# A change to a kernel

A Trainium2 kernel in raw Bass. Each change is traced through the code before it is run; then its result is given, and at the end why.

## The inputs

From the reference program:

~~~python
kernel_name = 'mk_gps_d1_gnn_r32_877eb1'
~~~

The reference program's inputs, by name, type and shape:

~~~text
x: float32 [625, 768]
src: int32 [10625]
dst: int32 [10625]
L0_gnn_W1s: float32 [768, 768]
L0_gnn_b1s: float32 [768]
L0_gnn_W1d: float32 [768, 768]
L0_gnn_b1d: float32 [768]
L0_gnn_attn1: float32 [8, 96]
L0_gnn_ln1_w: float32 [768]
L0_gnn_ln1_b: float32 [768]
L0_gnn_Wos: float32 [768, 768]
L0_gnn_bos: float32 [768]
L0_gnn_Wod: float32 [768, 768]
L0_gnn_bod: float32 [768]
L0_gnn_attno: float32 [1, 768]
L0_gnn_lno_w: float32 [768]
L0_gnn_lno_b: float32 [768]
L0_mix_qkv_w: float32 [2304, 768]
L0_mix_qkv_b: float32 [2304]
L0_mix_proj_w: float32 [768, 768]
L0_mix_proj_b: float32 [768]
L0_mix_proj_mat: float32 [256, 64]
L0_ffn_gate_weight: float32 [8, 768]
L0_ffn_gate_bias: float32 [8]
L0_ffn_w1: float32 [8, 512, 768]
L0_ffn_w2: float32 [8, 768, 512]
L0_ffn_w3: float32 [8, 512, 768]
L0_ffn_sw1: float32 [512, 768]
L0_ffn_sw2: float32 [768, 512]
L0_ffn_sw3: float32 [512, 768]
~~~

## The kernel

This version passes the check below. Parts that the changes do not touch are left out, as marked.

~~~python
from contextlib import ExitStack
import concourse.bass as bass
from concourse import mybir
ACT = mybir.ActivationFunctionType
ALU = mybir.AluOpType
AX = mybir.AxisListType
F32 = mybir.dt.float32
F32R = mybir.dt.float32r
F16 = mybir.dt.float16
I32 = mybir.dt.int32
N = 625
P = 125
T = N // P
D = 768
KC = D // 128
HALF = D // 2
TP = 626
# ... lines 18 to 21 left out
HEADS1 = 8
DX = D + HEADS1
MH = 12
MD = 64
MF = 256
EXPERTS = 9
INTER = 512
# ... lines 29 to 32 left out
PIECE = 1536
def build(nc, x, src, dst, W1s, b1s, W1d, b1d, attn1, ln1_w, ln1_b, Wos, bos, Wod, bod, attno, lno_w,
          lno_b, qkv_wT, qk_bcols, v_brow, proj_wT, proj_b, proj_matT, gate_wT, gate_bias, moe_w, out):
    ctx = ExitStack()
    with ctx:
        def sem(name):
            return ctx.enter_context(nc.semaphore(name))
        def sb(name, shape, dt, stack=ctx):
            return stack.enter_context(nc.sbuf_tensor(name, shape, dt))
        def zone(tensors):
            with ExitStack() as here:
                return [sb(name, shape, dt, here) for name, shape, dt in tensors]
        def dram(name, shape):
            return nc.dram_tensor(name, shape, F32, kind="Internal").ap()
        WL = [DX, D + 1]
        table_src = [dram(f"table_src{l}", (N, WL[l])) for l in range(2)]
        table_dst = [dram(f"table_dst{l}", (N, WL[l])) for l in range(2)]
        HL = [HEADS1, 1]
        dense_logits = [dram(f"dense_logits{l}", (N * N, HL[l])) for l in range(2)]
        ident = sb("ident", [128, 128], F32)
# ... lines 53 to 63 left out
        stats = sb("stats", [P, T, 2, 6], F32)
        mv = sb("mv", [P, T, 2], F32)
        std = sb("std", [P, T], F32)
        rstd = sb("rstd", [P, T], F32)
        eps_ln = sb("eps_ln", [128, 1], F32)
# ... lines 69 to 71 left out
        mix_rden = sb("mix_rden", [P, T, MH], F32)
# ... lines 73 to 84 left out
        counts, rows = zone([("counts", [P, T, N], F32), ("rows", [P, 4, D], F32)])
        (hid,) = zone([("hid", [128, 2, IC, TP], F32R)])
        sb("zone_d", [128, T * N + 4 * D], F32)
        fs = sb("fs", [P, T, DX], F32)
        (wraw8,) = zone([("wraw8", [128, KC, HALF], F32)])
        xt = sb("xt", [128, T * D], F32)
        xt_v = xt[:, 0:KC * N].rearrange("p (k n) -> p k n", k=KC)
        x2 = xt[0:P, :].rearrange("p (t d) -> p t d", t=T)
        (at,) = zone([("at", [128, 2, KC, TP], F32R)])
        mix_qt, mix_kt, mix_v, mix_kp, mix_kv = zone([
# ... lines 95 to 101 stand in the diff
            ("wraw0", [128, KC, HALF], F32), ("wraw1", [128, KC, HALF], F32), ("fd_stage", [P, T, DX], F32)])
# ... lines 103 to 111 stand in the diff
            ("wp8", [128, 2, KC, HALF], F32R), ("wp9", [128, 2, KC, HALF], F32R)])
        wp, wraw = [wp0, wp1] * 4 + [wp8, wp9], [wraw0, wraw1] * 4 + [wraw8, wraw9]
        _, neg, elu_o_t, elu_m_t = zone([
            ("under_neg", [P, 6 * KC * HALF + T * DX], F32), ("neg", [P, N], F32),
            ("elu_o", [P, D], F32), ("elu_m", [P, D], F32)])
        dl2, dpt2, elu_o2, elu_m2 = zone([
            ("dl2", [P, T, N], F32), ("dpt2", [P, 4 * N], F32), ("elu_o2", [P, D], F32), ("elu_m2", [P, D], F32)])
        _, gnn, _, xf = zone([
            ("under_gnn", [P, 2 * G * DX], F32), ("gnn", [P, T, D], F32),
            ("under_xf", [P, 6 * 6 * INTER - 2 * G * DX - 2 * T * D], F32), ("xf", [P, T, D], F32)])
        (we,) = zone([("we", [128, 6, 6 * INTER], F32R)])
        _, eraw, silu = zone([("under_we", [128, 6 * 6 * INTER], F32), ("eraw", [128, 3, PIECE], F32),
                              ("silu", [128, 2, TP], F32)])
# ... lines 125 to 136 stand in the diff
        tables_written = sem("tables_written")
        pool_turn = sem("pool_turn")
        neg_ready, filled = sem("neg_ready"), sem("filled")
        gathered = [[sem(f"gathered{l}_{j}") for j in range(G)] for l in range(2)]
        ext_ready, z_ready, relu_ready = sem("ext_ready"), sem("z_ready"), sem("relu_ready")
# ... lines 142 to 145 left out
        dl_loaded = [[sem(f"dl_loaded{l}_{i}") for i in range((2, T)[l])] for l in range(2)]
# ... lines 147 to 149 left out
        pt_full = [sem(f"pt_full{l}") for l in range(2)]
        pt_copied = [sem(f"pt_copied{l}") for l in range(2)]
# ... lines 152 to 155 left out
        out_ready = [sem(f"out_ready{l}") for l in range(2)]
        mixc_loaded = sem("mixc_loaded")
        mixw_loaded = [sem(f"mixw_loaded{i}") for i in range(2)]
        mix_full, mix_used = sem("mix_full"), sem("mix_used")
# ... lines 160 to 166 stand in the diff
        e_hi, e_lo = sem("e_hi"), sem("e_lo")
        up_full, silu_done, hid_f, hid_hi, hid_lo = (sem(n) for n in
            ("up_full", "silu_done", "hid_f", "hid_hi", "hid_lo"))
        down_full, down_used = sem("down_full"), sem("down_used")
        out_stored = sem("out_stored")
        step = sem("step")
# ... lines 173 to 184 stand in the diff
        PT_SLOTS = 4
        AGG_LAG, COPY_LAG, NORM_LAG, ELU_LAG, OUT_LAG = 2, (3, 0), (4, 2), (5, 2), (6, 2)
        def row(v):
# ... lines 188 to 194 stand in the diff
                sp.dma_start(rows[:, slot, :], row(v)).then_inc(rows_loaded[name], 16)
            def load_half(q):
# ... lines 197 to 199 left out
                sp.dma_start(wraw[q][:, :, :], w.rearrange("(k p) n -> p k n", p=128)
                             [:, :, h * HALF:(h + 1) * HALF]).then_inc(raw_loaded[q % 2], 16)
# ... lines 202 to 207 left out
            sp.dma_start(gate_b[:, :], gate_bias.rearrange("(a d) -> a d", a=1).to_broadcast([P, 8])).then_inc(small_loaded, 16)
            sp.dma_start(gate_w_raw[:, :, :], gate_wT.rearrange("(k p) n -> p k n", p=128)).then_inc(small_loaded, 16)
            def fill(l, cs):
                for c in cs:
                    sp.dma_start(cell_rows[l][c].rearrange("p (h s) -> p h s", s=N),
                                 neg[:, :].unsqueeze(1).to_broadcast([P, HL[l], N])).then_inc(filled, 16)
            load_half(2)
            sp.wait_ge(neg_ready, 1)
            fill(0, (0,))
            load_half(3)
# ... lines 218 to 229 stand in the diff
                if l == 0:
                    sp.wait_ge(hot_used, ET)
                for c in range(T):
# ... lines 233 to 235 left out
                    if c >= 2:
                        sp.wait_ge(exp_ready[l], (c - 1) * HL[l])
                    sp.dma_start(dl1[c % 2][:, :], cell_rows[l][c]).then_inc(dl_loaded[l][c % 2], 16)
            store_tables(0)
            load_rows(0, ln1_w, 'ln1')
# ... lines 241 to 263 stand in the diff
                    sp.dma_start(mix_w[:, r % 2, :, s * 128:(s + 1) * 128], qkv_pairs[r][:, :, s, :]).then_inc(mixw_loaded[r % 2], 16)
# ... lines 265 to 271 stand in the diff
                sp.dma_start(eraw[:, q % 3, :], moe_w[bass.ds(e, 1) if not isinstance(e, int) else slice(e, e + 1), q, :, :]
                             .rearrange("a p n -> (a p) n")).then_inc(eraw_loaded[q % 3], 16)
# ... lines 274 to 283 left out
            sp.dma_start(out.rearrange("(t p) d -> p t d", p=P), x2).then_inc(out_stored, 16)
            sp.wait_ge(out_stored, 16)
        @block.gpsimd
        def _(pool):
            pool.memset(ident[:, :], 0.0).then_inc(const_ready, 1)
            pool.wait_ge(const_ready, 1)
            pool.affine_select(out=ident[:, :], in_=ident[:, :], compare_op=ALU.not_equal, fill=1.0, base=0,
                               pattern=[[-1, 128]], channel_multiplier=1).then_inc(const_ready, 1)
            pool.iota(iota_i[:, :], pattern=[[1, TP]], base=0, channel_multiplier=0).then_inc(const_ready, 1)
# ... lines 293 to 299 stand in the diff
                    pool.indirect_dma_start(
                        out=ring_s[:, j, 0:WL[l]], out_offset=None, in_=table_src[l],
# ... lines 302 to 305 left out
                def scatter(j):
                    pool.indirect_dma_start(
                        out=dense_logits[l], out_offset=bass.IndirectOffsetOnAxis(ap=idx_cur[:, j, 2:3], axis=0),
                        in_=logits[:, j, 0:HL[l]], in_offset=None).then_inc(scattered[l], 16)
# ... lines 310 to 329 left out
            pool.wait_ge(prep_done, 2)
            edges(1)
        @block.scalar
        def _(act):
            ticks = [0]
            def after(ins):
# ... lines 336 to 351 stand in the diff
                    if q >= 2:
# ... lines 353 to 361 stand in the diff
                one = slice(t, t + 1) if first else bass.ds(t, 1)
                if not first:
                    act.wait_ge(hot_used, t - G + 1)
                act.activation(hot_d[:, j, :], iota_h[0:P, :], ACT.Square, scale=0.25,
                               bias=dst_bias[:, one]).then_inc(hot_square, 1)
                act.wait_ge(hot_square, t + 1)
                act.activation(hot_d[:, j, :], hot_d[:, j, :], ACT.Relu, scale=-16.0, bias=1.0).then_inc(hot_d_ready, 1)
                act.wait_ge(z_ready, t + 1)
                act.activation(ring_s[:, j, 0:D], ring_s[:, j, 0:D], ACT.Relu, scale=0.8).then_inc(relu_ready, 1)
# ... lines 371 to 376 left out
            for c in range(T):
                act.copy(counts[:, c, 0:512], ps[0:P, c, :])
# ... lines 379 to 390 stand in the diff
                        act.wait_ge(max_ready[l], c + 1)
                    if l == 0:
                        if c >= 2:
                            act.wait_ge(pt_full[l], u - 2 * H + 1)
                        o, i = dl1[2 + c % 2][:, h, :], dl1[c % 2][:, :].rearrange("p (s h) -> p h s", h=H)[:, h, :]
                    else:
                        o = i = dl2[:, c, :]
                    act.activation(o, i, ACT.Exp, bias=mxv[:, c, h:h + 1]).then_inc(exp_ready[l], 1)
# ... lines 399 to 405 stand in the diff
                    if 0 <= v < H * T:
                        act.wait_ge(pt_full[l], v + 1)
# ... lines 408 to 410 left out
                        act.copy(pt[:, m * N:(m + 1) * N], pt_psum(v)).then_inc(pt_copied[l], 1)
                    c, rest = divmod(u - ELU_LAG[l] + 1, H)
                    if rest == 0 and 1 <= c <= T:
                        elu_m = (elu_m_t, elu_m2)[l][:, :]
# ... lines 415 to 437 stand in the diff
                    last = act.activation(dstt[:, m, c0:c1], ps[:, b, 0:c1 - c0], ACT.Identity,
                                          bias=qk_bias[:, which * KC + r:which * KC + r + 1])
                elif kind == "v":
# ... lines 441 to 446 left out
                elif kind == "qp":
                    c0, c1 = MIX_COLS[i % 2]
                    last = features(mix_qp[:, h, i // 2, c0:c1], ps[:, b, 0:c1 - c0])
                elif kind == "kv":
                    last = act.copy(mix_kv[:, h, :, :], ps[:, b, 0:2 * (MD + 1)].rearrange("p (m d) -> p m d", m=2))
# ... lines 452 to 465 stand in the diff
            def split_hi(e, qs):
                for q in qs:
                    act.wait_ge(eraw_loaded[q % 3], 32 * e + 16 * (q // 3 + 1))
                    m, h = q // 2, q % 2
                    act.copy(we[:, 2 * m, h * PIECE:(h + 1) * PIECE], eraw[:, q % 3, :]).then_inc(e_hi, 1)
            def expert(e, first):
# ... lines 472 to 477 left out
                for j in range(IC):
# ... lines 479 to 483 left out
                    act.activation(silu[:, j % 2, 314:TP], ps[:, a + 1, 0:312], ACT.Silu).then_inc(silu_done, 1)
                    act.wait_ge(hid_f, IC * e + j + 1)
                    act.copy(hid[:, 0, j, :], silu[:, j % 2, :]).then_inc(hid_hi, 1)
# ... lines 487 to 490 left out
        def _(dve):
            ticks = [0]
            def after(ins):
# ... lines 494 to 534 stand in the diff
                    dve.tensor_tensor(wp[q][:, 1, :, :], wraw[q][:, :, :], wp[q][:, 0, :, :].bitcast(F32),
                                      ALU.subtract).then_inc(w_lo, 1)
            def products_out(q, dest, bias_row, name, attention=False, tiles=range(T)):
                h = q % 2
                dve.wait_ge(rows_loaded[name], 48 if name == "gat1" else 32 if name == "gat2" else 16)
                for t in tiles:
                    u = 5 * q + t
                    dve.wait_ge(mm_full, u + 1)
                    dve.tensor_tensor(dest[:, t, h * HALF:(h + 1) * HALF], ps[0:P, u % 4, 0:HALF],
                                      rows[:, bias_row, h * HALF:(h + 1) * HALF], ALU.add).then_inc(mm_used, 1)
                    if attention:
                        dve.wait_ge(mm_used, u + 1)
# ... lines 547 to 557 left out
            dve.wait_ge(idx_loaded, 32)
            dve.wait_ge(const_ready, 3)
# ... lines 560 to 566 left out
            after(dve.memset(cw[:, :, 8:9], 1.0))
            after(dve.scalar_tensor_tensor(out=idx_all[:, :, 2], in0=dst_f[:, :], scalar=float(N), in1=src_f[:, :],
# ... lines 569 to 578 stand in the diff
            weights_lo([3])
            products_out(2, fd_stage, 1, "gat1", attention=True)
            products_out(3, fd_stage, 1, "gat1", attention=True)
            def edges_first():
                DH = D // HEADS1
                dve.wait_ge(prep_done, 1)
# ... lines 585 to 612 left out
            def edges_second():
# ... lines 614 to 616 left out
                def tile(i, j, first, base):
# ... lines 618 to 626 left out
                    dve.scalar_tensor_tensor(out=ring_d[:, j, 0:D], in0=ring_s[:, j, 0:D], scalar=0.0, in1=rows[:, 2, :],
                                             op0=ALU.max, op1=ALU.mult, accum_out=relu_dot[:, j:j + 1]).then_inc(step, 1)
                    dve.wait_ge(step, n + 2)
                    dve.tensor_tensor(logits[:, j, 0:1], relu_dot[:, j:j + 1], ring_s[:, j, D:D + 1], ALU.add).then_inc(edge_done[1], 1)
# ... lines 631 to 636 left out
                def divide():
                    dve.wait_ge(mix_used, len(MIX_STEPS))
# ... lines 639 to 647 stand in the diff
                    if n == DIV_AT:
                        divide()
# ... lines 650 to 656 stand in the diff
                for u in range(3 * G - DIV_AT - TR_AT - 2, 2 * T):
# ... lines 658 to 674 stand in the diff
                elu_o, elu_m = (elu_o_t[:, :], elu_m_t[:, :]) if l == 0 else (elu_o2[:, :], elu_m2[:, :])
                def maxima(c, h0, h1):
# ... lines 677 to 680 left out
                def negate(c):
                    dve.tensor_scalar(mxv[:, c, 0:H], mxv[:, c, 0:H], -1.0, None, ALU.mult).then_inc(max_ready[l], 1)
# ... lines 683 to 690 left out
                if l == 1:
                    for c in range(1, T):
                        after(maxima(c, 0, 1))
# ... lines 694 to 700 stand in the diff
                        if c + 1 < T and 1 <= h <= 4:
# ... lines 702 to 705 left out
                    if l == 1 and u == 0:
                        dve.memset(at[:, :, :, N:TP].bitcast(F32), 0.0)
                        dve.wait_ge(xagain_loaded, 16)
                        dve.wait_ge(mm_used, 50)
# ... lines 710 to 713 left out
                    c, rest = divmod(u - NORM_LAG[l] + 1, H)
# ... lines 715 to 737 left out
                    c, rest = divmod(u - OUT_LAG[l] + 1, H)
                    if rest == 0 and 1 <= c <= T:
# ... lines 740 to 742 left out
                        if l == 0:
                            last = dve.scalar_tensor_tensor(out=dest[:, c, :], in0=elu_m, scalar=-1.0, in1=elu_o,
                                                            op0=ALU.add, op1=ALU.add)
# ... lines 746 to 777 stand in the diff
            weights_lo([7])
            products_out(6, fd_stage, 1, "gat2", attention=True)
            products_out(7, fd_stage, 1, "gat2", attention=True)
            dve.memset(mix_v[:, :, :, :, MD:MD + 1], 1.0).then_inc(prep_done, 1)
            edges_second()
            dve.wait_ge(rows_loaded["ln2"], 32)
# ... lines 784 to 791 stand in the diff
                    m, h = q // 2, q % 2
                    part = slice(h * PIECE, (h + 1) * PIECE)
                    dve.tensor_tensor(we[:, 2 * m + 1, part], eraw[:, q % 3, :], we[:, 2 * m, part].bitcast(F32),
                                      ALU.subtract).then_inc(e_lo, 1)
# ... lines 796 to 852 left out
        def _(pe):
            def mm3(o, lt, r, start, stop):
# ... lines 855 to 873 stand in the diff
                    for k in range(KC):
                        last = mm3(ps[0:P, u % 4, 0:HALF],
                                   lambda s: at[:, s, k, t * P:(t + 1) * P],
# ... lines 877 to 887 stand in the diff
            pe.wait_ge(hot_d_ready, 1)
            cbanks = [(c, 0, 0, 512) for c in range(T)] + [(5 if c < 4 else 6, c * 113 if c < 4 else 0, 512, N) for c in range(T)]
# ... lines 890 to 900 left out
            with pe.Fori(1, NG) as i:
                for j in range(G):
# ... lines 903 to 921 stand in the diff
                        pe.wait_ge(probs_ready[l], u + 1)
                        if u >= 2:
                            pe.wait_ge(pt_copied[l], u - 1)
# ... lines 925 to 927 left out
                        last.then_inc(pt_full[l], 1)
                    v = u - AGG_LAG
                    if v >= 0:
                        c, h = divmod(v, H)
                        m = v % PT_SLOTS
                        pe.wait_ge(pt_copied[l], v + 1)
                        if h == 0 and c >= 2:
                            pe.wait_ge(elu_min[l], c - 1)
                        for part in range(1 if H > 1 else 2):
                            w = DH if H > 1 else HALF
                            col = h * DH + part * HALF
                            o = ps[0:P, 4 + 2 * (c % 2) + col // HALF, col % HALF:col % HALF + w]
                            for s in range(T):
                                last = pe.matmul(o, pt[:, m * N + s * P:m * N + (s + 1) * P], fs[:, s, col:col + w],
# ... lines 942 to 956 stand in the diff
            def emptied(kind, r, h):
                pe.wait_ge(mix_used, mix_count(kind, r, h))
            for n, (kind, r, h, i) in enumerate(MIX_STEPS):
# ... lines 960 to 995 left out
                else:
                    emptied("qp", r, h)
                    emptied("kv", r, h)
                    for t in range(T):
                        for f in range(2):
# ... lines 1001 to 1025 stand in the diff
            w2v = [we[:, 4 + s, :].rearrange("p (k d) -> p k d", d=D) for s in range(2)]
            def expert(e, first):
# ... lines 1028 to 1069 left out
MIX_STEPS = mixer_steps()
# ... lines 1071 to 1073 left out
def mix_bank(n):
    kind, _, h, _ = MIX_STEPS[n]
# ... lines 1076 to 1122 left out
~~~

## The check

Each version is built for the chip and then run in the instruction-level simulator with its race detector on. The run must end, and the outputs must be finite and agree with the reference within bounds. A version can fail by a data race, a semaphore race, a deadlock, NaN or inf, wrong values, a read of memory that it has not written, or a refusal by the build. The simulator fills memory that was never written with NaN and refuses most reads of bytes that still belong to an earlier tile.

## Change 1, to the kernel above

~~~diff
--- before.py
+++ after.py
@@ -95,7 +95,7 @@
             ("mix_qt", [128, 2, N], F32), ("mix_kt", [128, 2, N], F32), ("mix_v", [P, 2, T, 2, MD + 1], F32),
             ("mix_kp", [P, 2, T, MF], F32), ("mix_kv", [128, 2, 2, MD + 1], F32)])
         dl1 = zone([("dl_a", [P, N * 8], F32), ("dl_b", [P, N * 8], F32), ("de_a", [P, 8, N], F32),
-                    ("de_b", [P, 8, N], F32), ("dpt", [P, 40 * P], F32)])
+                    ("de_b", [P, 8, N], F32), ("under_raw", [P, 2 * KC * TP - 5000 + 1], F32), ("dpt", [P, 4 * N], F32)])
         sb("zone_a", [128, 2 * KC * TP], F32)
         wp0, wp1, wraw0, wraw1, fd_stage = zone([
             ("wp0", [128, 2, KC, HALF], F32R), ("wp1", [128, 2, KC, HALF], F32R),
@@ -103,9 +103,9 @@
         ring_s, ring_d, hot_s, hot_d = zone([
             ("ring_s", [P, G, DX], F32), ("ring_d", [P, G, DX], F32),
             ("hot_s", [P, G, TP], F16), ("hot_d", [P, G, TP], F16)])
-        _, mix_w, mix_out, pmt, v_row, mix_qp = zone([
+        _, mix_w, pmt, v_row, mix_out, mix_qp = zone([
             ("under_ring", [P, 2 * G * DX], F32), ("mix_w", [128, 2, KC, 3 * 128], F32),
-            ("mix_out", [P, T, MH, MD + 1], F32), ("pmt", [128, MF], F32), ("v_row", [1, D], F32),
+            ("pmt", [128, MF], F32), ("v_row", [1, D], F32), ("mix_out", [P, T, MH, MD + 1], F32),
             ("mix_qp", [128, 2, 2, N], F32)])
         _, wraw9, wp8, wp9 = zone([
             ("under_ring2", [P, 2 * G * DX], F32), ("wraw9", [128, KC, HALF], F32),
@@ -125,12 +125,13 @@
         sb("zone_c", [128, 6 * 6 * INTER + 3 * PIECE + 2 * TP - T * D], F32)
         b1 = sb("b1", [P, T, D], F32)
         ps = ctx.enter_context(nc.psum_tensor("ps", [128, 8, 512], F32))
-        x_loaded, idx_loaded, const_ready, prep_done = (sem(n) for n in
-            ("x_loaded", "idx_loaded", "const_ready", "prep_done"))
+        x_loaded = [sem(f"x_loaded{t}") for t in range(T)]
+        idx_loaded, const_ready, prep_done = (sem(n) for n in
+            ("idx_loaded", "const_ready", "prep_done"))
         small_loaded = sem("small_loaded")
         rows_loaded = {name: sem("rows_" + name) for name in ("gat1", "ln1", "attn2", "gat2", "ln2", "proj")}
         ln_var, ln_std, ln_done = sem("ln_var"), sem("ln_std"), sem("ln_done")
-        tr_full, tr_hi, tr_lo, xt_copied = sem("tr_full"), sem("tr_hi"), sem("tr_lo"), sem("xt_copied")
+        tr_full, tr_hi, tr_lo = sem("tr_full"), sem("tr_hi"), sem("tr_lo")
         raw_loaded = [sem(f"raw_loaded{i}") for i in range(2)]
         w_hi, w_lo = sem("w_hi"), sem("w_lo")
         mm_full, mm_used = sem("mm_full"), sem("mm_used")
@@ -160,7 +161,6 @@
         mixr_done = sem("mixr_done")
         mixo_done = sem("mixo_done")
         xagain_loaded, xagain_used = sem("xagain_loaded"), sem("xagain_used")
-        xf_ready, xf_full, xf_hi, xf_lo = sem("xf_ready"), sem("xf_full"), sem("xf_hi"), sem("xf_lo")
         gate_full, gate_exp, gate_done = sem("gate_full"), sem("gate_exp"), sem("gate_done")
         gw_hi, gw_lo = sem("gw_hi"), sem("gw_lo")
         eraw_loaded = [sem(f"eraw_loaded{i}") for i in range(3)]
@@ -173,12 +173,14 @@
         astep = sem("astep")
         def pt_psum(u):
             return ps[0:P, 2 * (u % 2):2 * (u % 2) + 2, :].rearrange("p a b -> p (a b)")[:, 512 - 4 * P:512 + P]
-        def xf_psum(c):
-            return (ps[:, 2 * (c % 2):2 * (c % 2) + 2, :].rearrange("p a b -> p (a b)")[:, 512 - 4 * P:512 + 2 * P]
+        def tr_psum(n, t):
+            b = (0 if n in (1, 3) else 4) + 2 * (t % 2)
+            return (ps[:, b:b + 2, :].rearrange("p a b -> p (a b)")[:, 512 - 4 * P:512 + 2 * P]
                     .rearrange("p (k n) -> p k n", k=KC))
+        def ln_count(n, t):
+            return n * T + t + 1 if n < 2 else 2 * T + 2 * t + (n - 2) + 1
         block = ctx.enter_context(nc.Block())
-        TR = KC
-        MM = 10
+        TABLES = 16 * 2 * T
         cell_rows = [dense_logits[l].rearrange("(t p s) h -> t p (s h)", t=T, p=P) for l in range(2)]
         weights = [W1s, W1d, Wos, Wod, proj_wT]
         half_of = [(w, h) for w in weights for h in range(2)]
@@ -188,7 +190,8 @@
             return v.rearrange("(a d) -> a d", a=1).to_broadcast([P, D])
         @block.sync
         def _(sp):
-            sp.dma_start(b1[:, :, :], x.rearrange("(t p) d -> p t d", p=P)).then_inc(x_loaded, 16)
+            for t in range(T):
+                sp.dma_start(b1[:, t, :], x[t * P:(t + 1) * P, :]).then_inc(x_loaded[t], 16)
             sp.dma_start(src_i[:, :], src.rearrange("(p t) -> p t", p=P)).then_inc(idx_loaded, 16)
             sp.dma_start(dst_i[:, :], dst.rearrange("(p t) -> p t", p=P)).then_inc(idx_loaded, 16)
             def load_rows(slot, v, name):
@@ -218,12 +221,11 @@
             fill(0, range(1, T))
             fill(1, range(T))
             def store_tables(l):
-                sp.wait_ge(mm_used, 20 * l + 10)
-                sp.wait_ge(ext_ready, 2 * T * l + T)
-                sp.dma_start(table_src[l].rearrange("(t p) d -> p t d", p=P), fs[:, :, 0:WL[l]]).then_inc(tables_written, 16)
-                sp.wait_ge(mm_used, 20 * l + 20)
-                sp.wait_ge(ext_ready, 2 * T * l + 2 * T)
-                sp.dma_start(table_dst[l].rearrange("(t p) d -> p t d", p=P), fd_stage[:, :, 0:WL[l]]).then_inc(tables_written, 16)
+                for n, (table, rows_of) in enumerate(((table_src[l], fs), (table_dst[l], fd_stage))):
+                    for t in range(T):
+                        sp.wait_ge(mm_used, 20 * l + 10 * n + 5 + t + 1)
+                        sp.wait_ge(ext_ready, (2 * l + n) * T + t + 1)
+                        sp.dma_start(table[t * P:(t + 1) * P, :], rows_of[:, t, 0:WL[l]]).then_inc(tables_written, 16)
             def load_logits(l):
                 sp.wait_ge(scattered[l], 16 * ET)
                 sp.wait_ge(edge_done[l], ET)
@@ -241,23 +243,25 @@
             load_rows(1, ln1_b, 'ln1')
             load_logits(0)
             load_rows(2, attno, 'attn2')
-            sp.wait_ge(ln_done, 2)
-            load_rows(0, bos, 'gat2')
-            load_rows(1, bod, 'gat2')
+            def load_gat2():
+                sp.wait_ge(ln_done, 2 * T)
+                load_rows(0, bos, 'gat2')
+                load_rows(1, bod, 'gat2')
+            sp.wait_ge(pt_full[0], 4 * HEADS1)
             for q in range(4, 8):
-                if q == 4:
-                    sp.wait_ge(out_ready[0], T)
                 load_half(q)
+                if q == 5:
+                    load_gat2()
             store_tables(1)
-            load_rows(0, lno_w, 'ln2')
-            load_rows(1, lno_b, 'ln2')
-            load_rows(3, proj_b, 'proj')
-            sp.wait_ge(tables_written, 64)
             sp.dma_start(pmt[0:MD, :], proj_matT).then_inc(mixc_loaded, 16)
             sp.dma_start(pmt[MD:128, :], proj_matT).then_inc(mixc_loaded, 16)
             sp.dma_start(v_row[:, :], v_brow).then_inc(mixc_loaded, 16)
             qkv_pairs = qkv_wT.rearrange("(k p) (s r m) -> r p k s m", p=128, s=3, m=128)
             for r in range(KC):
+                if r == 2:
+                    load_rows(0, lno_w, 'ln2')
+                    load_rows(1, lno_b, 'ln2')
+                    load_rows(3, proj_b, 'proj')
                 if r >= 2:
                     sp.wait_ge(mix_full, mix_count("v", r - 2, 0))
                 for s in range(3):
@@ -265,7 +269,7 @@
             sp.wait_ge(mix_full, mix_count("v", KC - 1, 0))
             load_half(8)
             load_half(9)
-            sp.wait_ge(tr_full, 3 * TR)
+            sp.wait_ge(tr_full, 3 * T)
             sp.dma_start(b1[:, :, :], x.rearrange("(t p) d -> p t d", p=P)).then_inc(xagain_loaded, 16)
             load_logits(1)
             def load_piece(e, q):
@@ -293,7 +297,7 @@
             pool.memset(eps_ln[:, :], LN_EPS).then_inc(const_ready, 1)
             pool.memset(neg[:, :], NEG).then_inc(neg_ready, 1)
             def edges(l):
-                pool.wait_ge(tables_written, 32 * (l + 1))
+                pool.wait_ge(tables_written, TABLES * (l + 1))
                 pool.wait_ge(prep_done, 1)
                 pool.wait_ge(filled, 160)
                 def gather(j):
@@ -336,16 +340,15 @@
                 ticks[0] += 1
                 ins.then_inc(astep, 1)
                 act.wait_ge(astep, ticks[0])
-            def ln_sqrt(n, ts=slice(0, T)):
-                act.wait_ge(ln_var, n + 1)
-                act.activation(std[:, ts], mv[:, ts, 1], ACT.Sqrt, bias=eps_ln[0:P, :]).then_inc(ln_std, 1)
-            def transposed_hi(n, keep=False):
-                for k in range(KC):
-                    u = n * TR + k
-                    a = 4 + 2 * (u % 2)
-                    act.wait_ge(tr_full, u + 1)
-                    act.copy(at[:, 0, k, 0:4 * P], ps[:, a, 0:4 * P])
-                    act.copy(at[:, 0, k, 4 * P:N], ps[:, a + 1, 0:P]).then_inc(tr_hi, 1)
+            def ln_sqrt(n, t):
+                act.wait_ge(ln_var, ln_count(n, t))
+                act.activation(std[:, t:t + 1], mv[:, t, 1:2], ACT.Sqrt, bias=eps_ln[0:P, :]).then_inc(ln_std, 1)
+            def transposed_hi(n, t):
+                cols = slice(t * P, (t + 1) * P)
+                act.wait_ge(tr_full, n * T + t + 1)
+                if n == 0:
+                    act.copy(xt_v[:, :, cols], tr_psum(n, t))
+                act.copy(at[:, 0, :, cols], tr_psum(n, t)).then_inc(tr_hi, 1)
             def weights_hi(qs):
                 for q in qs:
                     act.wait_ge(raw_loaded[q % 2], 16 * (q // 2 + 1))
@@ -353,9 +356,14 @@
                         act.wait_ge(mm_full, 5 * (q - 1))
                     act.copy(wp[q][:, 0, :, :], wraw[q][:, :, :]).then_inc(w_hi, 1)
             act.wait_ge(const_ready, 4)
-            ln_sqrt(0)
-            weights_hi([0, 1])
-            transposed_hi(0)
+            for t in range(T + 2):
+                if t < T:
+                    ln_sqrt(0, t)
+                if t == T:
+                    weights_hi([0])
+                if t >= 2:
+                    transposed_hi(0, t - 2)
+            weights_hi([1])
             weights_hi([2, 3])
             act.wait_ge(prep_done, 1)
             def relu(t, j, first=False):
@@ -379,12 +387,9 @@
                 b, o = (5, c * 113) if c < 4 else (6, 0)
                 last = act.copy(counts[:, c, 512:N], ps[0:P, b, o:o + 113])
             last.then_inc(counts_ready, 1)
-            def xf_transposed_hi(c):
-                act.wait_ge(xf_full, c + 1)
-                act.copy(at[:, 0, :, c * P:(c + 1) * P], xf_psum(c)).then_inc(xf_hi, 1)
             def dense(l):
                 H = HL[l]
-                pt = dl1[4] if l == 0 else dpt2
+                pt = dl1[5] if l == 0 else dpt2
                 def exps(u):
                     c, h = divmod(u, H)
                     if h == 0:
@@ -399,7 +404,7 @@
                 if l == 1:
                     for u in range(T):
                         exps(u)
-                for u in range(H * T + OUT_LAG[l]):
+                for u in range(H * T + OUT_LAG[l] + (2 if l == 0 else 0)):
                     if l == 0 and u < H * T:
                         exps(u)
                     v = u - COPY_LAG[l]
@@ -415,23 +420,30 @@
                         act.wait_ge(elu_min[l], c)
                         act.activation(elu_m, elu_m, ACT.Exp).then_inc(elu_exp[l], 1)
                         if l == 1:
-                            ln_sqrt(2 + 2 * (c - 1), slice(c - 1, c))
+                            ln_sqrt(2, c - 1)
                             if c >= 3:
-                                xf_transposed_hi(c - 3)
-                            ln_sqrt(3 + 2 * (c - 1), slice(c - 1, c))
+                                transposed_hi(3, c - 3)
+                            ln_sqrt(3, c - 1)
+                        elif c == T:
+                            transposed_hi(1, 0)
+                            transposed_hi(1, 1)
+                    c, rest = divmod(u - OUT_LAG[l], H)
+                    if l == 0 and rest == 0 and 1 <= c <= T:
+                        ln_sqrt(1, c - 1)
             dense(0)
-            ln_sqrt(1)
-            weights_hi([4, 5])
-            transposed_hi(1)
-            weights_hi([6, 7])
+            weights_hi([4])
+            for t in range(2, T):
+                transposed_hi(1, t)
+            weights_hi([5, 6, 7])
             act.wait_ge(edge_done[1], 1)
-            act.wait_ge(tables_written, 64)
             def features(o, src):
                 after(act.activation(o, src, ACT.Relu, scale=1.0 / 16))
                 return act.activation(o, o, ACT.Copy, bias=1e-3)
             for n, (kind, r, h, i) in enumerate(MIX_STEPS):
                 act.wait_ge(mix_full, n + 1)
                 b, m = mix_bank(n), r % 2
+                if (kind, r, h, i) == ("qp", 0, 0, 0):
+                    act.wait_ge(tables_written, 2 * TABLES)
                 if kind in ("q", "k"):
                     which, dstt = (0, mix_qt) if kind == "q" else (1, mix_kt)
                     c0, c1 = MIX_COLS[i]
@@ -452,14 +464,15 @@
                 else:
                     last = act.copy(mix_out[:, :, 2 * r + h, :], ps[0:P, b, 0:T * (MD + 1)].rearrange("p (t d) -> p t d", t=T))
                 last.then_inc(mix_used, 1)
-            act.wait_ge(mixo_done, 1)
+            act.wait_ge(mixo_done, T)
             weights_hi([8, 9])
-            transposed_hi(2)
+            for t in range(T):
+                transposed_hi(2, t)
             act.wait_ge(small_loaded, 48)
             act.copy(gate_w_hi[:, :, :], gate_w_raw[:, :, :]).then_inc(gw_hi, 1)
             dense(1)
-            xf_transposed_hi(3)
-            xf_transposed_hi(4)
+            transposed_hi(3, 3)
+            transposed_hi(3, 4)
             act.wait_ge(gate_full, 1)
             act.activation(gate_s[:, :, :], ps[0:P, 7, 0:T * 8].rearrange("p (t e) -> p t e", t=T), ACT.Exp,
                            scale=-1.0).then_inc(gate_exp, 1)
@@ -494,41 +507,25 @@
                 ticks[0] += 1
                 ins.then_inc(step, 1)
                 dve.wait_ge(step, ticks[0])
-            def layer_norm(n, srct, dstt, wb=False):
-                for t in range(T):
-                    for h in range(2):
-                        last = dve.bn_stats(stats[:, t, h, :], srct[:, t, h * HALF:(h + 1) * HALF])
+            def ln_stats(t, src):
+                for h in range(2):
+                    last = dve.bn_stats(stats[:, t, h, :], src[:, h * HALF:(h + 1) * HALF])
                 after(last)
-                for t in range(T):
-                    last = dve.bn_aggr(mv[:, t, :], stats[:, t, :, :].rearrange("p a b -> p (a b)"))
-                last.then_inc(ln_var, 1)
-                dve.wait_ge(ln_std, n + 1)
-                after(dve.reciprocal(rstd[:, :], std[:, :]))
-                if wb:
-                    for s, op0, op1 in ((0, ALU.subtract, ALU.mult), (1, ALU.mult, ALU.add)):
-                        for t in range(T):
-                            last = dve.scalar_tensor_tensor(
-                                out=dstt[:, t, :], in0=(srct, dstt)[s][:, t, :],
-                                scalar=(mv[:, t, 0:1], rstd[:, t:t + 1])[s], in1=rows[:, s, :], op0=op0, op1=op1)
-                        if s == 0:
-                            after(last)
-                else:
-                    for t in range(T):
-                        last = dve.tensor_scalar(dstt[:, t, :], srct[:, t, :], mv[:, t, 0:1], rstd[:, t:t + 1],
-                                                 ALU.subtract, ALU.mult)
-                last.then_inc(ln_done, 1)
-                dve.wait_ge(ln_done, n + 1)
-            def transposed_lo(n):
-                for k in range(KC):
-                    u = n * TR + k
-                    a = 4 + 2 * (u % 2)
-                    dve.wait_ge(tr_hi, u + 1)
-                    if n == 0:
-                        dve.tensor_copy(xt_v[:, k, 0:4 * P], ps[:, a, 0:4 * P])
-                        dve.tensor_copy(xt_v[:, k, 4 * P:N], ps[:, a + 1, 0:P])
-                    dve.tensor_tensor(at[:, 1, k, 0:4 * P], ps[:, a, 0:4 * P], at[:, 0, k, 0:4 * P].bitcast(F32), ALU.subtract)
-                    dve.tensor_tensor(at[:, 1, k, 4 * P:N], ps[:, a + 1, 0:P], at[:, 0, k, 4 * P:N].bitcast(F32),
-                                      ALU.subtract).then_inc(tr_lo, 1)
+                dve.bn_aggr(mv[:, t, :], stats[:, t, :, :].rearrange("p a b -> p (a b)")).then_inc(ln_var, 1)
+            def ln_rstd(n, t):
+                dve.wait_ge(ln_std, ln_count(n, t))
+                after(dve.reciprocal(rstd[:, t:t + 1], std[:, t:t + 1]))
+            def normalise(t, src, dst):
+                return dve.tensor_scalar(dst, src, mv[:, t, 0:1], rstd[:, t:t + 1], ALU.subtract, ALU.mult)
+            def normalise_rows(t, v):
+                after(dve.scalar_tensor_tensor(out=v, in0=v, scalar=mv[:, t, 0:1], in1=rows[:, 0, :],
+                                               op0=ALU.subtract, op1=ALU.mult))
+                return dve.scalar_tensor_tensor(out=v, in0=v, scalar=rstd[:, t:t + 1], in1=rows[:, 1, :],
+                                                op0=ALU.mult, op1=ALU.add)
+            def transposed_lo(n, t):
+                cols = slice(t * P, (t + 1) * P)
+                dve.wait_ge(tr_hi, n * T + t + 1)
+                dve.tensor_tensor(at[:, 1, :, cols], tr_psum(n, t), at[:, 0, :, cols].bitcast(F32), ALU.subtract).then_inc(tr_lo, 1)
             def weights_lo(qs):
                 for q in qs:
                     dve.wait_ge(w_hi, q + 1)
@@ -569,10 +566,18 @@
                                            op0=ALU.mult, op1=ALU.add))
             dve.tensor_scalar(dst_bias[:, :], dst_f[:, :], -0.25, None, ALU.mult)
             first_indices()
-            dve.wait_ge(x_loaded, 16)
-            layer_norm(0, b1, b1)
-            weights_lo([0, 1])
-            transposed_lo(0)
+            for t in range(T + 2):
+                if t < T:
+                    dve.wait_ge(x_loaded[t], 16)
+                    ln_stats(t, b1[:, t, :])
+                if 1 <= t <= T:
+                    ln_rstd(0, t - 1)
+                    normalise(t - 1, b1[:, t - 1, :], b1[:, t - 1, :]).then_inc(ln_done, 1)
+                if t == T:
+                    weights_lo([0])
+                if t >= 2:
+                    transposed_lo(0, t - 2)
+            weights_lo([1])
             products_out(0, fs, 0, "gat1", attention=True)
             weights_lo([2])
             products_out(1, fs, 0, "gat1", attention=True)
@@ -639,9 +644,8 @@
                     dve.reciprocal(mix_rden[:, :, :], mix_out[:, :, :, MD]).then_inc(mixr_done, 1)
                     dve.wait_ge(mixr_done, 1)
                     for t in range(T):
-                        last = dve.tensor_tensor(b1[:, t, :].rearrange("p (h d) -> p h d", d=MD), mix_out[:, t, :, 0:MD],
-                                                 mix_rden[:, t, :].unsqueeze(2).to_broadcast([P, MH, MD]), ALU.mult)
-                    last.then_inc(mixo_done, 1)
+                        dve.tensor_tensor(b1[:, t, :].rearrange("p (h d) -> p h d", d=MD), mix_out[:, t, :, 0:MD],
+                                          mix_rden[:, t, :].unsqueeze(2).to_broadcast([P, MH, MD]), ALU.mult).then_inc(mixo_done, 1)
                 DIV_AT, TR_AT = 2, 4
                 for n in range(3 * G):
                     tile(NG - 3 + n // G, n % G, False, base)
@@ -650,7 +654,8 @@
                     if n in (DIV_AT + 2, DIV_AT + 3):
                         weights_lo([8 + n - DIV_AT - 2])
                     if n == DIV_AT + TR_AT:
-                        transposed_lo(2)
+                        for t in range(T):
+                            transposed_lo(2, t)
                     if n > DIV_AT + TR_AT + 1:
                         u = n - DIV_AT - TR_AT - 2
                         products_out(8 + u // T, x2, 3, "proj", tiles=(u % T,))
@@ -658,17 +663,6 @@
                     products_out(8 + u // T, x2, 3, "proj", tiles=(u % T,))
                 ticks[0] = base + 2 * ET
             edges_first()
-            def chunk_norm(n, c, src):
-                for h in range(2):
-                    last = dve.bn_stats(stats[:, c, h, :], src[:, h * HALF:(h + 1) * HALF])
-                after(last)
-                dve.bn_aggr(mv[:, c, :], stats[:, c, :, :].rearrange("p a b -> p (a b)")).then_inc(ln_var, 1)
-                dve.wait_ge(ln_std, n + 1)
-                after(dve.reciprocal(rstd[:, c:c + 1], std[:, c:c + 1]))
-            def xf_transposed_lo(c):
-                dve.wait_ge(xf_hi, c + 1)
-                cols = slice(c * P, (c + 1) * P)
-                dve.tensor_tensor(at[:, 1, :, cols], xf_psum(c), at[:, 0, :, cols].bitcast(F32), ALU.subtract).then_inc(xf_lo, 1)
             def dense(l, dest):
                 H = HL[l]
                 DH = D // H
@@ -694,7 +688,7 @@
                         negate(c)
                     for u in range(T):
                         probs(u)
-                for u in range(H * T + OUT_LAG[l]):
+                for u in range(H * T + OUT_LAG[l] + (2 if l == 0 else 0)):
                     if l == 0 and u < H * T:
                         c, h = divmod(u, H)
                         probs(u)
@@ -746,32 +740,39 @@
                         else:
                             last = dve.tensor_tensor(dest[:, c, :], elu_m, elu_o, ALU.add)
                         last.then_inc(out_ready[l], 1)
+                        dve.wait_ge(out_ready[l], c + 1)
                         if l == 1:
                             finish(c)
-                dve.wait_ge(out_ready[l], T)
+                        else:
+                            ln_stats(c, b1[:, c, :])
+                    if l == 0 and u in (H * T + 4, H * T + 6):
+                        transposed_lo(1, (u - H * T - 4) // 2)
+                    c, rest = divmod(u - OUT_LAG[l] - 1, H)
+                    if l == 0 and rest == 0 and 1 <= c <= T:
+                        if c == 1:
+                            dve.wait_ge(rows_loaded["ln1"], 32)
+                        ln_rstd(1, c - 1)
+                        normalise_rows(c - 1, b1[:, c - 1, :]).then_inc(ln_done, 1)
             def finish(c):
-                dve.wait_ge(out_ready[1], c + 1)
                 o = gnn[:, c, :]
-                chunk_norm(2 + 2 * c, c, o)
-                after(dve.scalar_tensor_tensor(out=o, in0=o, scalar=mv[:, c, 0:1], in1=rows[:, 0, :],
-                                               op0=ALU.subtract, op1=ALU.mult))
-                after(dve.scalar_tensor_tensor(out=o, in0=o, scalar=rstd[:, c:c + 1], in1=rows[:, 1, :],
-                                               op0=ALU.mult, op1=ALU.add))
+                ln_stats(c, o)
+                ln_rstd(2, c)
+                after(normalise_rows(c, o))
                 after(dve.tensor_tensor(x2[:, c, :], x2[:, c, :], o, ALU.add))
                 if c >= 2:
-                    xf_transposed_lo(c - 2)
-                chunk_norm(3 + 2 * c, c, x2[:, c, :])
-                dve.tensor_scalar(xf[:, c, :], x2[:, c, :], mv[:, c, 0:1], rstd[:, c:c + 1],
-                                  ALU.subtract, ALU.mult).then_inc(xf_ready, 1)
+                    transposed_lo(3, c - 2)
+                ln_stats(c, x2[:, c, :])
+                ln_rstd(3, c)
+                normalise(c, x2[:, c, :], xf[:, c, :]).then_inc(ln_done, 1)
             dve.wait_ge(counts_ready, 1)
             dve.wait_ge(scattered[0], 16 * ET)
             first_indices()
             dense(0, b1)
-            dve.wait_ge(rows_loaded["ln1"], 32)
-            layer_norm(1, b1, b1, wb=True)
-            weights_lo([4, 5])
+            weights_lo([4])
+            for t in range(2, T):
+                transposed_lo(1, t)
+            weights_lo([5])
             dve.wait_ge(rows_loaded["attn2"], 16)
-            transposed_lo(1)
             products_out(4, fs, 0, "gat2", attention=True)
             weights_lo([6])
             products_out(5, fs, 0, "gat2", attention=True)
@@ -784,8 +785,8 @@
             dve.wait_ge(gw_hi, 1)
             dve.tensor_tensor(gate_w_lo[:, :, :], gate_w_raw[:, :, :], gate_w_hi[:, :, :].bitcast(F32), ALU.subtract).then_inc(gw_lo, 1)
             dense(1, gnn)
-            xf_transposed_lo(3)
-            xf_transposed_lo(4)
+            transposed_lo(3, 3)
+            transposed_lo(3, 4)
             def split_lo(e, qs):
                 for q in qs:
                     dve.wait_ge(e_hi, 6 * e + q + 1)
@@ -855,19 +856,22 @@
                 pe.matmul(o, lt(0), r(0), start=start, stop=False)
                 pe.matmul(o, lt(0), r(1), start=False, stop=False)
                 return pe.matmul(o, lt(1), r(0), start=False, stop=stop)
-            def transposes(n, srct):
+            def transposes(n, t, src):
+                if n == 2:
+                    pe.wait_ge(mixo_done, t + 1)
+                else:
+                    pe.wait_ge(ln_done, (n - (n == 3)) * T + t + 1)
+                if t >= 2:
+                    pe.wait_ge(tr_lo, n * T + t - 1)
+                elif n in (1, 3):
+                    pe.wait_ge(pt_copied[n // 2], HL[n // 2] * T)
                 for k in range(KC):
-                    u = n * TR + k
-                    a = 4 + 2 * (u % 2)
-                    if u >= 2:
-                        pe.wait_ge(tr_lo, u - 1)
-                    for t in range(T):
-                        o = ps[:, a, t * P:(t + 1) * P] if t < 4 else ps[:, a + 1, 0:P]
-                        last = pe.transpose(o, srct[:, t, k * 128:(k + 1) * 128], ident[0:P, 0:P])
-                    last.then_inc(tr_full, 1)
-            def products(q):
+                    last = pe.transpose(tr_psum(n, t)[:, k, :], src[:, t, k * 128:(k + 1) * 128], ident[0:P, 0:P])
+                last.then_inc(tr_full, 1)
+            def products(q, n):
                 pe.wait_ge(w_lo, q + 1)
                 for t in range(T):
+                    pe.wait_ge(tr_lo, n * T + t + 1)
                     u = 5 * q + t
                     if u >= 4:
                         pe.wait_ge(mm_used, u - 3)
@@ -877,11 +881,10 @@
                                    lambda s: wp[q][:, s, k, :], k == 0, k == KC - 1)
                     last.then_inc(mm_full, 1)
             pe.wait_ge(const_ready, 2)
-            pe.wait_ge(ln_done, 1)
-            transposes(0, b1)
-            pe.wait_ge(tr_lo, TR)
+            for t in range(T):
+                transposes(0, t, b1)
             for q in range(4):
-                products(q)
+                products(q, 0)
             pe.wait_ge(mm_used, 20)
             pe.wait_ge(prep_done, 1)
             pe.wait_ge(hot_ready, 1)
@@ -903,19 +906,10 @@
                     pe.wait_ge(hot_ready, G * i + j + 1)
                     pe.wait_ge(hot_d_ready, G * i + j + 1)
                     count(j, False)
-            def xf_transposes(c):
-                pe.wait_ge(xf_ready, c + 1)
-                if c >= 2:
-                    pe.wait_ge(xf_lo, c - 1)
-                else:
-                    pe.wait_ge(pt_copied[1], T)
-                for k in range(KC):
-                    last = pe.transpose(xf_psum(c)[:, k, :], xf[:, c, k * 128:(k + 1) * 128], ident[0:P, 0:P])
-                last.then_inc(xf_full, 1)
             def dense(l):
                 H = HL[l]
                 DH = D // H
-                pt = dl1[4] if l == 0 else dpt2
+                pt = dl1[5] if l == 0 else dpt2
                 for u in range(H * T + AGG_LAG):
                     if u < H * T:
                         c, h = divmod(u, H)
@@ -942,15 +936,14 @@
                                                  start=s == 0, stop=s == T - 1)
                         last.then_inc(agg_full[l], 1)
                         if l == 1 and c >= 2:
-                            xf_transposes(c - 2)
+                            transposes(3, c - 2, xf)
             pe.wait_ge(counts_ready, 1)
             dense(0)
-            pe.wait_ge(out_ready[0], T)
-            pe.wait_ge(ln_done, 2)
-            transposes(1, b1)
-            pe.wait_ge(tr_lo, 2 * TR)
+            for t in range(T):
+                transposes(1, t, b1)
+            pe.wait_ge(tr_lo, 2 * T)
             for q in range(4, 8):
-                products(q)
+                products(q, 1)
             pe.wait_ge(mm_used, 40)
             pe.wait_ge(prep_done, 3)
             pe.wait_ge(mixc_loaded, 48)
@@ -1001,25 +994,24 @@
                             last = pe.matmul(ps[0:P, b, t * (MD + 1):(t + 1) * (MD + 1)], mix_qp[:, h, f, t * P:(t + 1) * P],
                                              mix_kv[:, h, f, :], start=f == 0, stop=f == 1)
                 last.then_inc(mix_full, 1)
-            pe.wait_ge(mixo_done, 1)
-            transposes(2, b1)
-            pe.wait_ge(tr_lo, 3 * TR)
+            for t in range(T):
+                transposes(2, t, b1)
             for q in (8, 9):
-                products(q)
+                products(q, 2)
             pe.wait_ge(mm_used, 50)
             dense(1)
             def gate_product(t):
-                pe.wait_ge(xf_lo, t + 1)
+                pe.wait_ge(tr_lo, 3 * T + t + 1)
                 for k in range(KC):
                     last = mm3(ps[0:P, 7, t * 8:(t + 1) * 8], lambda s: at[:, s, k, t * P:(t + 1) * P],
                                lambda s: (gate_w_hi, gate_w_lo)[s][:, k, :], k == 0, k == KC - 1)
                 return last
-            xf_transposes(3)
+            transposes(3, 3, xf)
             pe.wait_ge(gw_lo, 1)
             pe.wait_ge(elu_min[1], 4)
             for t in range(3):
                 gate_product(t)
-            xf_transposes(4)
+            transposes(3, 4, xf)
             gate_product(3)
             gate_product(4).then_inc(gate_full, 1)
             w13 = [[we[:, 2 * m + s, :].rearrange("p (k i) -> p k i", i=INTER) for s in range(2)] for m in range(2)]
~~~

### Trace

1. Hunks in order.
- Zone dl1: `dpt` shrinks to `4 * N`, behind a new `under_raw`.
- Mixer zone: `mix_out` moves behind `pmt` and `v_row`.
- Semaphores: five `x_loaded`; `xt_copied` and `xf_*` go.
- Helpers: `tr_psum`, `ln_count`, `TABLES`.
- SP: x per tile, tables per tile, earlier weight loads, `load_gat2`, later ln2/proj rows, one `tables_written` wait removed.
- Pool: threshold `TABLES*(l+1)`.
- ACT and DVE: layer norm and transposes by row tile, dense(0) extended by two trips, `mixo_done` per tile, ACT's table wait moved to the first "qp".
- PE: `transposes(n, t, src)` and `products(q, n)`.

2. Addresses, in floats from the start of zone_a. `zone` frees its tensors on leaving, so the zones that follow each other share a base. `at` is 0..7512. dl_a is 0..5000, dl_b 5000..10000, de_a 10000..15000, de_b 15000..20000. `under_raw` has 7512-5000+1 = 2513, so dpt is about 22513..25013. From 7512: wp0 to 12120, wp1 to 16728, wraw0 to 19032, wraw1 to 21336, fd_stage to 25216, then neg. dpt now sits inside fd_stage, off both wraw and short of neg. Its last slot is m=3, ending at 4*625 = 2500, the exact size. Both users take `dl1[5]`, the sixth entry.

3. Can the early `load_half(4)` overwrite live data? wraw0 and wraw1 cover 16728..21336, which hits de_b. de_b holds odd chunks, `dl1[2 + c % 2]`; the last is c=3, u=24..31. SP waits `pt_full[0], 4 * HEADS1` = 32, attached to the PE transposes of u=31, which follow exp and probs. Chunk 4 uses de_a. The remaining bytes, 20000..21336, are unused padding.

4. `load_gat2` overwrites rows 0 and 1 after `ln_done` 2*T = 10. ln_done gets 5 from n=0 and 5 from the dense(0) normalisations, the last of which reads rows 1. That wait is sufficient. SP itself is held between loads 5 and 6, while ACT's weights 4 and 5 need only loads 4 and 5.

5. First layer norm. DVE t=0: stats 0. t=1: stats 1, rstd 0, ln_done 1. t=2: stats 2, normalise 1, `transposed_lo(0, 0)` needing tr_hi 1. PE tile 0 needs ln_done 1; ACT t=2 does sqrt 2 and then hi 0. At t=5 DVE does normalise 4, weights_lo 0, lo 3; ACT does weights_hi 0, then hi 3. PE tile 4 needs tr_lo 3, given at DVE t=4. No cycle. mv is rewritten only after the matching ln_std wait.

6. PSUM shape: tr_psum spans columns 12..762 of a bank pair, six blocks of 125; k=3 ends at 512 and k=4 begins there, so no matmul crosses a bank. n=0 and n=2 use banks 4..7, products use 0..3. ACT and DVE reads of one pair are ordered by tr_hi, and PE's reuse by `tr_lo, n*T+t-1`. For n=1 the banks are 0..3, shared with pt_psum; t<2 waits `pt_copied` = 40, and products(4) starts after tr_lo 10.

7. xt_v is now written by ACT without its own increment; the following ACT copy carries tr_hi. The Trainium skill describes ScalarE's queue as strict FIFO; DVE's tr_lo follows tr_hi and PE waits for tr_lo before mixer reads. The first copy and the second write different buffers. Its PSUM source is fp32, legal for ScalarE.

8. dense(0) now has u=0..47. DVE ends tile 0 at u=13 (out_ready, stats); ACT takes the sqrt at u=14; DVE normalises at u=15. Tile 4: u=45, 46, 47, within the lengthened range. ln_count(1,0)=6 matches five earlier ln_var increments. DVE waits out_ready before bn_stats, and `after` separates the two operations of normalise_rows.

9. Could the tail deadlock? ACT at u=44 emits exp for c=5, then hi(1,0) and hi(1,1), needing tr_full 6 and 7. PE needs ln_done 6 and 7 (DVE u=15, 23) and pt_copied 40 (ACT u=42). DVE at u=44 does lo(1,0), at u=46 lo(1,1). PE tile 2 needs tr_lo 6. DVE's out step at u=45 needs the exp ACT has already issued. PE tile 4 needs tr_lo 8, from the lo(1,2) after weights_lo 4, which ACT's weights_hi 4 feeds. It all resolves.

10. Writing `at` at u=44 overlays dl_a and part of dl_b. ACT read dl_a last in exps(39), and ACT waited pt_full 40, which follows that read, before this write; the DVE maxima came before max_ready 5. DVE's half of `at` follows tr_hi. weights_hi 4 writes wp0's hi half over dl_b only after ACT waited pt_full 40, and DVE's weights_lo 4, whose half reaches de_a, follows w_hi.

11. Tables: 10 DMAs of 16 per layer make 160 = TABLES. Thresholds 160 and 320 each count every DMA issued by then. The SP waits run 6..10, 16..20 for l=0 and 26..30, 36..40 for l=1. The exact placement of ext_ready increments is left out; total T per table agrees with the old wait, and the mm_used wait names the second half of the same tile.

12. SP's dropped `tables_written` 64: what do pmt, v_row and mix_w cover? G is in an omitted line, but mix_w, pmt and v_row end at 2*G*776+5632 from 7512. The mixer zone fits zone_c (20452) only when G is at most 5: 13392, below fd_stage at 13824. They cover wp and wraw, whose readers finished by mm_used 40. mix_out and mix_qp can cover fd_stage; ACT waits `2 * TABLES` before the first qp, and a mixer output needs qp first.

13. Mixer end: each mixo_done releases one b1 tile; the first follows mix_used for every step, so banks 4..7 are empty. ACT waits T before wp8/wp9 cover mix_out. SP reloads b1 after tr_full 15. Rows ln2/proj follow mm_used 40, so rows 0 and 1 are no longer biases.

14. Final stage: ln_var numbers 11,12,13,... alternate n=2 and n=3; ln_done 11+t and tr_lo 16+t follow the first ten and fifteen. Gate waits match. Semaphore total falls by one; the dl1 zone grows a little and still ends below zone_c's end.

15. No fault appears in the printed lines. The riskiest new access is the wraw load during dense(0); `pt_full[0]` at 32 and the moved dpt close it. The residual risk is the hidden ext_ready code. Forecast: it passes.

Verdict before the run: it passes the check (chance of passing: 82 in 100).

### Result

The version passed the check.

## Why change 1 passed

A near version deadlocked:

~~~text
DeadlockException: Deadlock detected!
simulate(): machine quiescent with 21 timeline(s) still parked — deadlock:
  core 0 I-1563: parked on SemWait { wait: SyncWait { sync_type: semaphore, id: 118, ant_name: Some("tr_full"), wait_mode: sem_ge_imm, wait_value: Some(13), wait_reg: None }, receive_overhead_ns: 8 }
  core 0 I-202: parked on SemWait { wait: SyncWait { sync_type: semaphore, id: 118, ant_name: Some("tr_full"), wait_mode: sem_ge_imm, wait_value: Some(15), wait_reg: None }, receive_overhead_ns: 0 }
[cut]
~~~

From that version to this one:

~~~diff
--- before.py
+++ after.py
@@ -465,7 +465,8 @@
                     last = act.copy(mix_out[:, :, 2 * r + h, :], ps[0:P, b, 0:T * (MD + 1)].rearrange("p (t d) -> p t d", t=T))
                 last.then_inc(mix_used, 1)
+            act.wait_ge(mixo_done, T)
+            weights_hi([8, 9])
             for t in range(T):
                 transposed_hi(2, t)
-            weights_hi([8, 9])
             act.wait_ge(small_loaded, 48)
             act.copy(gate_w_hi[:, :, :], gate_w_raw[:, :, :]).then_inc(gw_hi, 1)
~~~

The place most easily broken is the third transpose round, where ACT and DVE must agree on order. DVE runs `weights_lo([8 + n - DIV_AT - 2])` at n = 4 and 5, and `transposed_lo(2, t)` only at n = 6. In this version ACT runs `act.wait_ge(mixo_done, T)` and `weights_hi([8, 9])` before its `transposed_hi(2, t)` loop, so w_hi reaches 9 and 10 and DVE moves on.

The near version put `weights_hi([8, 9])` after the loop. Only two transposed tiles can be in PSUM at once: PE tile 2 does `pe.wait_ge(tr_lo, n * T + t - 1)`, which is 11, while tr_lo stands at 10. So tr_full stops at 12. ACT's tile 2 waits for 13, DVE's weights_lo(8) waits for w_hi 9, and w_hi stands at 8 because ACT is stuck. That closes a cycle ACT, PE, DVE, ACT.

The message shows a wait on tr_full for 13, likely ACT (I-1563), and one for 15, likely SP's `sp.wait_ge(tr_full, 3 * T)` (I-202). The DVE and PE waits are not in the printed part of the message; they are read from the code. The rule comes from the code and the message. The added mixo_done wait also keeps wp8 and wp9 off mix_out, now that no transpose wait precedes them; dropping that wait alone is not run.

The trace in hindsight. The forecast was right. Step 13 came nearest: it covered `mixo_done`, the PSUM banks and mix_out, but never set ACT's order of `weights_hi([8, 9])` and `transposed_hi(2, t)` against DVE's order at n = 4, 5 and 6, so the risk shown by the near run stayed unexamined. Step 9 made the same kind of check for the second round and closed it. Step 12 inferred a limit on G, whose definition is left out; step 11 rested on hidden ext_ready increments, and step 7 on queue order. The run found no fault at those places in the simulator; it settles nothing about the chip.

To carry over. When transposes go to a tile-by-tile PSUM pair with a lag of two, compare the order of weight splits and transpose copies on ACT and DVE: a split that one engine needs before its first copy must not follow the whole copy loop on the other.
